# Bias adds of both attention layers moved from GPSIMD into the Vector engine's eviction, with a four-deep input ring

A Trainium2 kernel in raw Bass, reviewed for correctness before it was run.

## The reference

~~~python
import numpy as np
import jax
import jax.numpy as jnp
def _softmax(x, axis=-1):
    return jax.nn.softmax(x, axis=axis)
def _gelu(x):
    return jax.nn.gelu(x, approximate=True)
def _silu(x):
    return jax.nn.silu(x)
def _sigmoid(x):
    return jax.nn.sigmoid(x)
def _layernorm(x, axis=-1, eps=1e-05):
    m = jnp.mean(x, axis=axis, keepdims=True)
    v = jnp.var(x, axis=axis, keepdims=True)
    return (x - m) / jnp.sqrt(v + eps)
def _scatter_add(tgt, idx, src, axis=0):
    return tgt.at[idx].add(src)
def _segment_sum(src, seg, n):
    return jax.ops.segment_sum(src, seg, n)
kernel_name = 'mk_conv_seq_d2_conv_nchw512_r4_6c5825'
def setup_inputs(seed: int=0):
    np.random.seed(seed)
    _w = jnp.asarray
    def _rec_inputs():
        import jax
        import jax.numpy as jnp
        _gk = jax.random.key(seed)
        x = -0.0003929 + 0.9999 * jax.random.normal(jax.random.fold_in(_gk, 1), (32, 128, 32, 32), jnp.float32)
        return x
    x = _rec_inputs()
    def _L0_conv_setup():
        import jax, jax.numpy as jnp
        import numpy as np
        GROUPS = 32
        EPS = 1e-05
        def _group_norm(x, w, b):
            B, C, H, W = x.shape
            xg = x.reshape(B, GROUPS, C // GROUPS, H, W)
            mean = xg.mean(axis=(2, 3, 4), keepdims=True)
            var = xg.var(axis=(2, 3, 4), keepdims=True)
            xg = (xg - mean) * jax.lax.rsqrt(var + EPS)
            return xg.reshape(B, C, H, W) * w[None, :, None, None] + b[None, :, None, None]
        key = jax.random.key(seed)
        ks = jax.random.split(key, 7)
        B, C, H, W = (32, 128, 32, 32)
        x = jax.random.normal(ks[0], (B, C, H, W), dtype=jnp.float32)
        gn_w = jnp.ones((C,), dtype=jnp.float32)
        gn_b = jnp.zeros((C,), dtype=jnp.float32)
        qkv_w = jax.random.normal(ks[1], (3 * C, C), dtype=jnp.float32) * C ** (-0.5)
        qkv_b = jax.random.normal(ks[2], (3 * C,), dtype=jnp.float32) * 0.02
        proj_w = jax.random.normal(ks[3], (C, C), dtype=jnp.float32) * C ** (-0.5)
        proj_b = jax.random.normal(ks[4], (C,), dtype=jnp.float32) * 0.02
        return {'x': x, 'gn_w': gn_w, 'gn_b': gn_b, 'qkv_w': qkv_w, 'qkv_b': qkv_b, 'proj_w': proj_w, 'proj_b': proj_b}
    _L0_conv_all = _L0_conv_setup()
    _L0_conv_in = {k: v for k, v in _L0_conv_all.items() if k in ('gn_w', 'gn_b', 'qkv_w', 'qkv_b', 'proj_w', 'proj_b')}
    del _L0_conv_all
    def _L1_conv_setup():
        import jax, jax.numpy as jnp
        import numpy as np
        B, C, H, W = (4, 128, 16, 16)
        CQK = C // 8
        key = jax.random.key(seed)
        ks = jax.random.split(key, 8)
        s = 0.05
        return {'x': jax.random.normal(ks[0], (B, C, H, W), dtype=jnp.float32), 'Wq': jax.random.normal(ks[1], (CQK, C), dtype=jnp.float32) * s, 'bq': jax.random.normal(ks[2], (CQK,), dtype=jnp.float32) * s, 'Wk': jax.random.normal(ks[3], (CQK, C), dtype=jnp.float32) * s, 'bk': jax.random.normal(ks[4], (CQK,), dtype=jnp.float32) * s, 'Wv': jax.random.normal(ks[5], (C, C), dtype=jnp.float32) * s, 'bv': jax.random.normal(ks[6], (C,), dtype=jnp.float32) * s, 'gamma': jax.random.normal(ks[7], (1,), dtype=jnp.float32)}
    _L1_conv_all = _L1_conv_setup()
    _L1_conv_in = {k: v for k, v in _L1_conv_all.items() if k in ('Wq', 'bq', 'Wk', 'bk', 'Wv', 'bv', 'gamma')}
    del _L1_conv_all
    return {'x': x, 'L0_conv_gn_w': _L0_conv_in['gn_w'], 'L0_conv_gn_b': _L0_conv_in['gn_b'], 'L0_conv_qkv_w': _L0_conv_in['qkv_w'], 'L0_conv_qkv_b': _L0_conv_in['qkv_b'], 'L0_conv_proj_w': _L0_conv_in['proj_w'], 'L0_conv_proj_b': _L0_conv_in['proj_b'], 'L1_conv_Wq': _L1_conv_in['Wq'], 'L1_conv_bq': _L1_conv_in['bq'], 'L1_conv_Wk': _L1_conv_in['Wk'], 'L1_conv_bk': _L1_conv_in['bk'], 'L1_conv_Wv': _L1_conv_in['Wv'], 'L1_conv_bv': _L1_conv_in['bv'], 'L1_conv_gamma': _L1_conv_in['gamma']}
def reference(x, L0_conv_gn_w, L0_conv_gn_b, L0_conv_qkv_w, L0_conv_qkv_b, L0_conv_proj_w, L0_conv_proj_b, L1_conv_Wq, L1_conv_bq, L1_conv_Wk, L1_conv_bk, L1_conv_Wv, L1_conv_bv, L1_conv_gamma):
    import jax
    import jax.numpy as jnp
    def _L0_conv_ref(x, gn_w, gn_b, qkv_w, qkv_b, proj_w, proj_b):
        import jax, jax.numpy as jnp
        import numpy as np
        GROUPS = 32
        EPS = 1e-05
        def _group_norm(x, w, b):
            B, C, H, W = x.shape
            xg = x.reshape(B, GROUPS, C // GROUPS, H, W)
            mean = xg.mean(axis=(2, 3, 4), keepdims=True)
            var = xg.var(axis=(2, 3, 4), keepdims=True)
            xg = (xg - mean) * jax.lax.rsqrt(var + EPS)
            return xg.reshape(B, C, H, W) * w[None, :, None, None] + b[None, :, None, None]
        B, C, H, W = x.shape
        h = _group_norm(x, gn_w, gn_b).reshape(B, C, H * W)
        qkv = jnp.einsum('oc,bcn->bon', qkv_w, h) + qkv_b[None, :, None]
        q, k, v = jnp.split(qkv, 3, axis=1)
        scale = C ** (-0.5)
        attn = jax.nn.softmax(jnp.einsum('bcn,bcm->bnm', q, k) * scale, axis=-1)
        h = jnp.einsum('bcm,bnm->bcn', v, attn)
        h = jnp.einsum('oc,bcn->bon', proj_w, h) + proj_b[None, :, None]
        return x + h.reshape(B, C, H, W)
    def _L1_conv_ref(x, Wq, bq, Wk, bk, Wv, bv, gamma):
        import jax, jax.numpy as jnp
        import numpy as np
        B, C, H, W = (4, 128, 16, 16)
        CQK = C // 8
        b, c, h, w = x.shape
        hw = h * w
        q = jnp.einsum('bchw,dc->bdhw', x, Wq) + bq[None, :, None, None]
        k = jnp.einsum('bchw,dc->bdhw', x, Wk) + bk[None, :, None, None]
        v = jnp.einsum('bchw,dc->bdhw', x, Wv) + bv[None, :, None, None]
        q = q.reshape(b, -1, hw)
        k = k.reshape(b, -1, hw)
        v = v.reshape(b, -1, hw)
        attn = jax.nn.softmax(jnp.einsum('bdi,bdj->bij', q, k), axis=-1)
        out = jnp.einsum('bcj,bij->bci', v, attn).reshape(b, c, h, w)
        return gamma[0] * out + x
    def _gn(v, G=32, eps=1e-05):
        B_, C_, H_, W_ = v.shape
        g = v.reshape(B_, G, C_ // G, H_, W_)
        m = jnp.mean(g, axis=(2, 3, 4), keepdims=True)
        s = jnp.var(g, axis=(2, 3, 4), keepdims=True)
        return ((g - m) / jnp.sqrt(s + eps)).reshape(v.shape)
    def _ln_c(v, eps=1e-06):
        m = jnp.mean(v, axis=1, keepdims=True)
        s = jnp.var(v, axis=1, keepdims=True)
        return (v - m) / jnp.sqrt(s + eps)
    def _ln_t(v, eps=1e-05):
        m = jnp.mean(v, axis=-1, keepdims=True)
        s = jnp.var(v, axis=-1, keepdims=True)
        return (v - m) / jnp.sqrt(s + eps)
    def _to_tokens(v):
        B_, C_, H_, W_ = v.shape
        return v.reshape(B_, C_, H_ * W_).transpose(0, 2, 1)
    def _from_tokens(t, like):
        B_, C_, H_, W_ = like.shape
        return t.transpose(0, 2, 1).reshape(B_, C_, H_, W_)
    x = _L0_conv_ref(x, L0_conv_gn_w, L0_conv_gn_b, L0_conv_qkv_w, L0_conv_qkv_b, L0_conv_proj_w, L0_conv_proj_b)
    x = _L1_conv_ref(x, L1_conv_Wq, L1_conv_bq, L1_conv_Wk, L1_conv_bk, L1_conv_Wv, L1_conv_bv, L1_conv_gamma)
    return x
_drawn_inputs = setup_inputs
def setup_inputs(seed=0):
    import zlib
    import numpy as np
    out = dict(_drawn_inputs(seed))
    spreads = {'L0_conv_gn_w': (1.0, 0.2), 'L0_conv_gn_b': (0.0, 0.1)}
    factors = {'L0_conv_proj_b': 2.794,
     'L1_conv_Wq': 8.0,
     'L1_conv_bq': 8.0,
     'L1_conv_Wk': 8.0,
     'L1_conv_bk': 8.0,
     'L1_conv_Wv': 8.0,
     'L1_conv_bv': 8.0}
    for name, (base, spread) in spreads.items():
        noise = np.random.default_rng([zlib.crc32(name.encode()), seed]).standard_normal(out[name].shape)
        drawn = base * np.exp(spread * noise) if base else spread * noise
        out[name] = jnp.asarray(drawn.astype(out[name].dtype))
    for name, factor in factors.items():
        out[name] = (out[name] * factor).astype(out[name].dtype)
    return out
~~~

## The kernel before

This version passed the check below.

Parts that the change does not touch are left out, as marked.

~~~python
from contextlib import ExitStack
import math
import concourse.bass as bass
from concourse import mybir
F32 = mybir.dt.float32
F16 = mybir.dt.float16
ALU = mybir.AluOpType
ACT = mybir.ActivationFunctionType
AX = mybir.AxisListType
IMAGES = 32
C = 128
N = 1024
HALF = 512
TILES = N // C
PER_HALF = TILES // 2
CQK = C // 8
GROUP = C // 32
EPS = 1e-5
W_UP = 64.0
P_UP = 4096.0
BN = 6
RING = 4
ROWS = 3
VW = C + 2
GN_STEPS = 7
ROOT_STEPS = 4
K_SIDE, Q_SIDE = 1, 0
PARTS = (K_SIDE, K_SIDE, Q_SIDE, Q_SIDE)
TURNED = (slice(0, C), slice(C, 2 * C))
X_BUFS = 3
PAIRED = 2
SWING, ATTEND, ADD = (1, 0), 3, 4
FIRST_SLOT = -16
SETUP_QK, SETUP_V, SETUP_FOLD, SETUP_QK1, SET_UP = -8, -5, (0, 1), 2, 3
BIASED = -6
def start0(n):
    return n * TILES // 2 if n < PAIRED else (n - PAIRED // 2) * TILES
def start1(n):
    early = start0(PAIRED) + 1 + n * TILES
    return early if n < IMAGES - PAIRED else start1(IMAGES - PAIRED - 1) + TILES + (n - IMAGES + PAIRED) * TILES // 2
LAST_SLOT = start1(IMAGES - 1) + TILES // 2 + ADD
class Tile:
    def __init__(self, layer, n, t, lane, slot):
        self.layer, self.n, self.t, self.lane, self.slot = layer, n, t, lane, slot
        self.p = n % 2
# ... lines 46 to 58 left out
LANES = [tiles_of_lane(lane) for lane in range(2)]
TILE_AT = [{tile.slot: tile for tile in tiles} for tiles in LANES]
class Steps:
    def __init__(self, *parts, first={}):
        steps = [(offset(n) if callable(offset) else start0(n) + offset, n, part)
                 for n in range(IMAGES) for part, offset in enumerate(first.get(n, parts))]
        steps.sort(key=lambda step: step[0])
        self.number = {step[1:]: i + 1 for i, step in enumerate(steps)}
        self.slots = {}
        for slot, n, part in steps:
            self.slots.setdefault(slot, []).append((Image(n), part))
    def at(self, slot):
        return self.slots.get(slot, [])
    def count(self, n, part):
        return self.number[n, part]
class Image:
    def __init__(self, n):
        self.n, self.p = n, n % 2
    def at_least(self, n):
        return self.n >= n
LOADS = Steps(-16, first={3: (-13,)})
STATS = Steps(-12, -11, first={1: (-11, -11), 2: (-11, -11)})
GN = Steps(-10, -9)
ROOT, H_FULL = Steps(-8, first={1: (-9,), 2: (-6,)}), Steps(-7, first={1: (-8,), 2: (-5,)})
H_HEAD, H_TAIL = Steps(-7, first={2: (-5,)}), Steps(-6, first={1: (-7,), 2: (-4,)})
X_BIAS = Steps(-5, first={0: (2,), 1: (1,), 2: (0,), 3: (-4,)})
QK = Steps(-5, -4, -3, 0, first={0: (-5, -4, -3, -1), 1: (-4, -3, -2, -1), 2: (-4, -3, -2, 0)})
QK_SPLIT = Steps(-4, -3, -2, 1, first={0: (-5, -4, -3, -1), 1: (-3, -2, -1, 0), 2: (-3, -2, -1, 1)})
H_TAIL_FIRST = -6
V_SLOTS = {0: (1, 2), 1: (-1, 0)}
QK1_SLOTS = {0: (6, 7), 1: (8, 11), IMAGES - 1: (10, 11)}
V1_SLOTS = {0: (10, 11), 1: (9, 10), IMAGES - 1: (13, 14)}
V, QK1, V1 = (0, 1), (2, 3), (4, 5)
W = Steps(0, 1, 11, 15, 12, 14,
          first={n: V_SLOTS.get(n, (0, 1)) + QK1_SLOTS.get(n, (11, 15)) + V1_SLOTS.get(n, (12, 14))
                 for n in (0, 1, IMAGES - 1)})
QK1_COPY = Steps(12, 16, first={n: tuple(slot + 1 for slot in QK1_SLOTS[n]) for n in QK1_SLOTS})
X1_BIAS = Steps(15, first={0: (9,), IMAGES - 1: (12,)})
STORE = Steps(lambda n: start1(n) + 9, lambda n: start1(n) + 13,
              first={n: (lambda n: start1(n) + 6, lambda n: start1(n) + 8)
                     for n in range(IMAGES - PAIRED, IMAGES)})
def every_slot(body, first, end=LAST_SLOT + 1):
    for slot in range(first, end):
        body(slot)
def build(nc, x, gn_w, gn_b, qkv_w, qkv_b, proj_w, proj_b, Wq, bq, Wk, bk, Wv, bv, gamma, out):
    ctx = ExitStack()
    with ctx:
        def sb(name, shape, dt=F32):
            return ctx.enter_context(nc.sbuf_tensor(name, shape, dt))
        def ps(name, shape):
            return ctx.enter_context(nc.psum_tensor(name, shape, F32))
        def sem(name):
            return ctx.enter_context(nc.semaphore(name))
# ... lines 112 to 124 left out
        gnw = sb("gnw", [C, 1])
        gnb = sb("gnb", [C, 1])
        b_q = sb("b_q", [C, 1])
        b_k = sb("b_k", [C, 1])
        b_v = sb("b_v", [C, 1])
        b_proj = sb("b_proj", [C, 1])
        bias0 = sb("bias0", [C, 1])
        b1_qk = sb("b1_qk", [C, 2])
        b1_masked = sb("b1_masked", [C, 2])
        masks = sb("masks", [C, 2])
        mask_parts = sb("mask_parts", [C, 4])
        b1_v = sb("b1_v", [C, 1])
        gam = sb("gam", [C, 1])
        gam_bv = sb("gam_bv", [C, 1])
        x_raw = sb("x_raw", [C, X_BUFS, N])
        xb = sb("xb", [C, 2, N])
        stats = sb("stats", [C, 2, BN])
        mv = sb("mv", [C, 2])
        minus_half = sb("minus_half", [C, 1])
        warm = sb("warm", [C, 1])
        gs = sb("gs", [C, 8])
        h32 = sb("h32", [C, N])
        h_head = sb("h_head", [C, 2, N], F16)
        h_tail = sb("h_tail", [C, 2, N], F16)
        qk32 = sb("qk32", [C, 2, 2, HALF])
        qk_head = sb("qk_head", [C, 2, 2, N], F16)
        qk_tail = sb("qk_tail", [C, 2, 2, N], F16)
        v_head = sb("v_head", [C, 2, TILES, VW], F16)
        v_tail = sb("v_tail", [C, 2, TILES, C], F16)
        x1 = sb("x1", [C, 2, N])
        x1b = sb("x1b", [C, 2, N])
        qk1 = sb("qk1", [C, 2, 3, HALF], F16)
        qk1_masked = sb("qk1_masked", [C, HALF], F16)
        v1_head = sb("v1_head", [C, 2, TILES, VW], F16)
        v1_tail = sb("v1_tail", [C, 2, TILES, C], F16)
        y = sb("y", [C, 2, HALF])
        prob = sb("prob", [C, 2, N])
        rows = [sb(f"rows{l}", [C, ROWS, 2, N], F16) for l in range(2)]
        nmax = [sb(f"nmax{l}", [C, TILES]) for l in range(2)]
        ebias = sb("ebias", [C, TILES])
        rinv = [sb(f"rinv{l}", [C, TILES]) for l in range(2)]
        normal = [sb(f"normal{l}", [C, C]) for l in range(2)]
        pt = [sb(f"pt{l}", [C, RING, 2 * TILES, C], F16) for l in range(2)]
        scores = [ps(f"scores{l}", [C, N]) for l in range(2)]
        mixed = [ps(f"mixed{l}", [C, HALF]) for l in range(2)]
        bank_t, bank_w = (ps(f"bank_{b}", [C, HALF]) for b in "tw")
# ... lines 171 to 174 left out
        gn_loaded = sem("gn_loaded")
        waited = sem("waited")
        waited_dve = sem("waited_dve")
        waited_sp = sem("waited_sp")
        consts_made = sem("consts_made")
        setup_pe = sem("setup_pe")
        setup_dve = sem("setup_dve")
        x_loaded = [sem(f"x_loaded{b}") for b in range(X_BUFS)]
        y_stored = [sem(f"y_stored{h}") for h in range(2)]
        gn_dve = sem("gn_dve")
        gn_pe = sem("gn_pe")
        gn_root = sem("gn_root")
        h32_done = sem("h32_done")
        h_head_done = sem("h_head_done")
        h_tail_done = sem("h_tail_done")
        x_biased = sem("x_biased")
        qk_made = sem("qk_made")
        qk_out = sem("qk_out")
        qk_headed = sem("qk_headed")
        qk_tailed = sem("qk_tailed")
        v_headed = sem("v_headed")
        w_made = sem("w_made")
        w_tailed = sem("w_tailed")
        qk1_headed = sem("qk1_headed")
        qk1_copied = sem("qk1_copied")
        v1_headed = sem("v1_headed")
        x1_done = sem("x1_done")
        x1_biased = sem("x1_biased")
        y_done = sem("y_done")
        scored = [sem(f"scored{l}") for l in range(2)]
        maxed = [sem(f"maxed{l}") for l in range(2)]
        ebiased = sem("ebiased")
        exped = [sem(f"exped{l}") for l in range(2)]
        inverted = [sem(f"inverted{l}") for l in range(2)]
        normed = [sem(f"normed{l}") for l in range(2)]
        turned = [sem(f"turned{l}") for l in range(2)]
        row_headed = [sem(f"row_headed{l}") for l in range(2)]
        row_tailed = [sem(f"row_tailed{l}") for l in range(2)]
        swung = [[sem(f"swung{l}_{r}") for r in range(RING)] for l in range(2)]
        attended = [sem(f"attended{l}") for l in range(2)]
        block = ctx.enter_context(nc.Block())
        B_LOADS, B1_LOADS, W_LOADS = 6, 16, 4
        DVE_QK, DVE_B_Q, DVE_V, DVE_FOLD, DVE_BIAS, DVE_QK1, DVE_ALL = 4, 5, 8, 10, 11, 12, 20
# ... lines 218 to 226 left out
        def _(sp):
            col = lambda v: v.rearrange("(p a) -> p a", a=1)
            def load_first(n):
                sp.dma_start(x_raw[:, n, :], x_img[n]).then_inc(x_loaded[n], 16)
            def swing(tile):
                l, i = tile.lane, tile.i
# ... lines 233 to 238 left out
                                       rows[l][:, i % ROWS, :, :].rearrange("p s n -> p (s n)")
                                       ).then_inc(swung[l][i % RING], 16)
            def body(slot):
                if tile := TILE_AT[0].get(slot - SWING[0]):
                    swing(tile)
                if tile := TILE_AT[1].get(slot - SWING[1]):
                    swing(tile)
            load_first(0)
            for j in range(3):
                sp.dma_start(w_qkv[:, j, :], qkv_w[j * C:(j + 1) * C, :]).then_inc(w_qkv_loaded, 16)
            load_first(1)
            for dst, src in ((w_proj[:, :], proj_w), (w1_v[:, :], Wv), (w1_qk[0:CQK, :], Wq),
                             (w1_qk[CQK:2 * CQK, :], Wk)):
                sp.dma_start(dst, src).then_inc(w_loaded, 16)
            load_first(2)
            for h in range(2):
                for r in range(8):
                    src = bk if (r < 4) == (h == 0) else bq
                    sp.dma_start(b1_qk[r * CQK:(r + 1) * CQK, h:h + 1], col(src)).then_inc(b1_loaded, 16)
            every_slot(body, 0)
            for h in range(2):
                sp.wait_ge(y_stored[h], 16 * IMAGES)
        @block.gpsimd
        def _(pool):
            nc.gpsimd.memset(ident[:, :], 0.0).then_inc(consts_made, 1)
            nc.gpsimd.memset(group_mean[:, :], 1.0 / GROUP).then_inc(consts_made, 1)
            pool.wait_ge(consts_made, 2)
            nc.gpsimd.affine_select(out=ident[:, :], in_=ident[:, :], compare_op=ALU.not_equal, fill=1.0,
                                    base=0, pattern=[[-1, C]], channel_multiplier=1).then_inc(consts_made, 1)
            gm = group_mean[:, :].rearrange("p (g e) -> p g e", e=GROUP)
            nc.gpsimd.affine_select(out=gm, in_=gm, compare_op=ALU.is_ge, fill=0.0, base=0,
                                    pattern=[[-GROUP, C // GROUP], [0, GROUP]],
                                    channel_multiplier=1).then_inc(consts_made, 1)
            nc.gpsimd.memset(minus_half[:, :], -0.5).then_inc(consts_made, 1)
            pool.wait_ge(consts_made, 5)
            nc.gpsimd.affine_select(out=gm, in_=gm, compare_op=ALU.is_ge, fill=0.0, base=GROUP - 1,
                                    pattern=[[GROUP, C // GROUP], [0, GROUP]],
                                    channel_multiplier=-1).then_inc(consts_made, 1)
            nc.gpsimd.memset(v_head[:, :, :, C:VW], 1.0).then_inc(consts_made, 1)
            nc.gpsimd.memset(v1_head[:, :, :, C:VW], 1.0).then_inc(consts_made, 1)
            def stand_apart():
                pool.sem_inc(waited, 1)
            def head_row0(tile):
                pool.wait_ge(exped[0], tile.i + 1)
                stand_apart()
                if early := rows_before(tile):
                    pool.wait_ge(swung[0][early.i % RING], swings(early))
                    stand_apart()
                nc.gpsimd.tensor_scalar(rows[0][:, tile.i % ROWS, 0, :], prob[:, tile.i % 2, :], 1.0, 1.0, ALU.mult,
                                        ALU.mult).then_inc(row_headed[0], 1)
            def tail_row0(tile):
                pool.wait_ge(row_headed[0], tile.i + 1)
                nc.gpsimd.tensor_tensor(rows[0][:, tile.i % ROWS, 1, :], prob[:, tile.i % 2, :],
                                        rows[0][:, tile.i % ROWS, 0, :], ALU.subtract).then_inc(row_tailed[0], 1)
            def gn_root_out(im):
                s = im.n * ROOT_STEPS
                if im.n == 0:
                    pool.wait_ge(gn_loaded, 32)
                    stand_apart()
                if im.at_least(1):
                    pool.wait_ge(h_head_done, im.n)
                    stand_apart()
                pool.wait_ge(gn_dve, im.n * GN_STEPS + GN_STEPS)
                nc.gpsimd.tensor_tensor(gs[:, 3:4], gs[:, 6:7], minus_half[:, :],
                                        ALU.pow).then_inc(gn_root, 1)
                pool.wait_ge(gn_root, s + 1)
                nc.gpsimd.tensor_tensor(gs[:, 4:5], gs[:, 3:4], gnw[:, :], ALU.mult).then_inc(gn_root, 1)
                pool.wait_ge(gn_root, s + 2)
                nc.gpsimd.tensor_tensor(gs[:, 7:8], gs[:, 0:1], gs[:, 4:5], ALU.mult).then_inc(gn_root, 1)
                pool.wait_ge(gn_root, s + 3)
                nc.gpsimd.tensor_tensor(gs[:, 5:6], gnb[:, 0:1], gs[:, 7:8], ALU.subtract).then_inc(gn_root, 1)
            def h_full(im):
                pool.wait_ge(gn_root, im.n * ROOT_STEPS + ROOT_STEPS)
                stand_apart()
                nc.gpsimd.tensor_scalar(h32[:, :], x_raw[:, im.n % X_BUFS, :], gs[:, 4:5], gs[:, 5:6], ALU.mult,
                                        ALU.add).then_inc(h32_done, 1)
            def h_tail_out(im):
                pool.wait_ge(h_head_done, im.n + 1)
                pool.wait_ge(h32_done, im.n + 1)
                nc.gpsimd.tensor_tensor(h_tail[:, im.p, :], h32[:, :], h_head[:, im.p, :],
                                        ALU.subtract).then_inc(h_tail_done, 1)
            def x_bias(im):
                if im.n == 0:
                    pool.wait_ge(setup_dve, DVE_BIAS)
                if im.at_least(2):
                    pool.wait_ge(x1_done, im.n * TILES - TILES)
                    stand_apart()
                nc.gpsimd.tensor_scalar(xb[:, im.p, :], x_raw[:, im.n % X_BUFS, :], bias0[:, 0:1], 1.0, ALU.add,
                                        ALU.mult).then_inc(x_biased, 1)
            def x1_bias(im):
                pool.wait_ge(x1_done, im.n * TILES + TILES)
                stand_apart()
                if im.at_least(2):
                    pool.wait_ge(y_done, im.n * TILES - TILES)
                    stand_apart()
                nc.gpsimd.tensor_scalar(x1b[:, im.p, :], x1[:, im.p, :], gam_bv[:, 0:1], 1.0,
                                        ALU.add, ALU.mult).then_inc(x1_biased, 1)
            def qk_split(im, j):
                s, h = PARTS[j], j % 2
                part = (slice(None), im.p, s, slice(h * HALF, (h + 1) * HALF))
                pool.wait_ge(qk_out, QK.count(im.n, j))
                stand_apart()
                if im.n == 1 and j == 0:
                    pool.wait_ge(qk_tailed, 4)
                    stand_apart()
                nc.gpsimd.tensor_scalar(qk_head[part], qk32[:, s, h, :], 1.0, 1.0, ALU.mult,
                                        ALU.mult).then_inc(qk_headed, 1)
                pool.wait_ge(qk_headed, QK_SPLIT.count(im.n, j))
                nc.gpsimd.tensor_tensor(qk_tail[part], qk32[:, s, h, :], qk_head[part],
                                        ALU.subtract).then_inc(qk_tailed, 1)
            def body(slot):
                for im, _ in ROOT.at(slot):
                    gn_root_out(im)
                for im, _ in H_FULL.at(slot):
                    h_full(im)
                for im, _ in H_TAIL.at(slot):
                    if im.n:
                        h_tail_out(im)
                for im, _ in X1_BIAS.at(slot):
                    x1_bias(im)
                for im, _ in X_BIAS.at(slot):
                    x_bias(im)
                for im, j in QK_SPLIT.at(slot):
                    if im.n:
                        qk_split(im, j)
                if tile := TILE_AT[0].get(slot):
                    head_row0(tile)
                    tail_row0(tile)
            every_slot(body, FIRST_SLOT)
        @block.scalar
        def _(act):
            col = lambda v: v.rearrange("(p a) -> p a", a=1)
            def exponent0(tile):
                act.wait_ge(ebiased, tile.i + 1)
                if tile.i >= 2:
                    act.wait_ge(row_tailed[0], tile.i - 1)
                nc.scalar.activation(prob[:, tile.i % 2, :], scores[0][:, :], ACT.Exp,
                                     bias=ebias[:, tile.i % TILES:tile.i % TILES + 1], scale=1.0).then_inc(exped[0], 1)
            def exponent1(tile):
                act.wait_ge(maxed[1], tile.i + 1)
                nc.scalar.activation(scores[1][:, :], scores[1][:, :], ACT.Exp,
                                     bias=nmax[1][:, tile.i % TILES:tile.i % TILES + 1],
                                     scale=1.0).then_inc(exped[1], 1)
            def head_row1(tile):
                if early := rows_before(tile):
                    act.wait_ge(swung[1][early.i % RING], swings(early))
                act.wait_ge(exped[1], tile.i + 1)
                nc.scalar.activation(rows[1][:, tile.i % ROWS, 0, :], scores[1][:, :], ACT.Copy,
                                     scale=P_UP).then_inc(row_headed[1], 1)
            def load_x(im):
                act.wait_ge(x_biased, im.n - X_BUFS + 1)
                act.wait_ge(h32_done, im.n - X_BUFS + 1)
                act.wait_ge(h_head_done, im.n - X_BUFS + 1)
                act.dma_start(x_raw[:, im.n % X_BUFS, :], x_img[im.n]).then_inc(x_loaded[im.n % X_BUFS], 16)
            def store_y(im, h):
                act.wait_ge(y_done, im.n * TILES + PER_HALF * (h + 1))
                act.dma_start(out_img[im.n, :, h * HALF:(h + 1) * HALF], y[:, h, :]).then_inc(y_stored[h], 16)
            def norm(tile):
                l = tile.lane
                act.wait_ge(inverted[l], tile.i + 1)
                nc.scalar.activation(normal[l][:, :], mixed[l][:, 0:C], ACT.Copy,
                                     scale=rinv[l][:, tile.i % TILES:tile.i % TILES + 1]).then_inc(normed[l], 1)
            def qk_copy_out(im, j):
                s, h = PARTS[j], j % 2
                act.wait_ge(qk_made, QK.count(im.n, j))
                if im.at_least(1):
                    act.wait_ge(qk_tailed, QK_SPLIT.count(im.n - 1, j))
                bias, scale = (b_q, C ** -0.5 / W_UP) if s == Q_SIDE else (b_k, 1.0 / W_UP)
                nc.scalar.activation(qk32[:, s, h, :], qk_bank(im, j), ACT.Identity, bias=bias[:, 0:1],
                                     scale=scale).then_inc(qk_out, 1)
            def qk1_mask_out(im, h):
                act.wait_ge(w_made, W.count(im.n, QK1[h]))
                nc.scalar.activation(qk1_masked[:, :], bank_w[:, :], ACT.Identity, bias=b1_masked[:, h:h + 1],
                                     scale=masks[:, h:h + 1]).then_inc(qk1_headed, 1)
            def qk1_copy(im, h):
                act.wait_ge(w_tailed, W.count(im.n, QK1[h]))
                queries, copy = ((slice(64, 128), slice(0, 64)), (slice(0, 64), slice(64, 128)))[h]
                nc.scalar.activation(qk1[copy, im.p, 2, :], qk1[queries, im.p, h, :],
                                     ACT.Copy).then_inc(qk1_copied, 1)
            def h_head_out(im):
                act.wait_ge(gn_root, im.n * ROOT_STEPS + ROOT_STEPS)
                if im.at_least(2):
                    act.wait_ge(w_made, W.count(im.n - 2, V[1]))
                nc.scalar.activation(h_head[:, im.p, :], x_raw[:, im.n % X_BUFS, :], ACT.Identity, bias=gs[:, 5:6],
                                     scale=gs[:, 4:5]).then_inc(h_head_done, 1)
            def v_head_out(im, h):
                act.wait_ge(w_made, W.count(im.n, V[h]))
                nc.scalar.activation(v_head[:, im.p, PER_HALF * h:PER_HALF * (h + 1), 0:C],
                                     bank_w[:, :].rearrange("p (t c) -> p t c", c=C), ACT.Copy,
                                     scale=1.0 / W_UP).then_inc(v_headed, 1)
            def v1_head_out(im, h):
                act.wait_ge(w_made, W.count(im.n, V1[h]))
                nc.scalar.activation(v1_head[:, im.p, PER_HALF * h:PER_HALF * (h + 1), 0:C],
                                     bank_w[:, :].rearrange("p (t c) -> p t c", c=C),
                                     ACT.Copy).then_inc(v1_headed, 1)
            def body(slot):
# ... lines 435 to 458 left out
                for im, h in STORE.at(slot):
                    store_y(im, h)
            act.dma_start(gnw[:, :], col(gn_w)).then_inc(gn_loaded, 16)
            act.dma_start(gnb[:, :], col(gn_b)).then_inc(gn_loaded, 16)
            for dst, src in ((b_q, col(qkv_b[0:C])), (b_k, col(qkv_b[C:2 * C])),
                             (b_v, col(qkv_b[2 * C:3 * C])), (b_proj, col(proj_b)), (b1_v, col(bv)),
                             (gam, col(gamma).partition_broadcast(C))):
                act.dma_start(dst[:, :], src).then_inc(b_loaded, 16)
            act.wait_ge(consts_made, 8)
            nc.scalar.activation(warm[:, :], minus_half[:, :], ACT.Exp)
            every_slot(body, FIRST_SLOT, BIASED)
            act.wait_ge(b_loaded, 16 * B_LOADS)
            act.wait_ge(setup_dve, DVE_B_Q)
            every_slot(body, BIASED, SET_UP)
            act.wait_ge(b1_loaded, 16 * B1_LOADS)
            act.wait_ge(setup_dve, DVE_ALL)
            every_slot(body, SET_UP)
        @block.vector
        def _(dve):
# ... lines 478 to 482 left out
            def exp_bias(tile):
                at = slice(tile.i % TILES, tile.i % TILES + 1)
                dve.wait_ge(maxed[0], tile.i + 1)
                nc.vector.tensor_scalar(ebias[:, at], nmax[0][:, at], math.log(P_UP), 1.0,
                                        ALU.add, ALU.mult).then_inc(ebiased, 1)
            def invert(tile):
                l = tile.lane
                dve.wait_ge(attended[l], tile.i + 1)
                nc.vector.reciprocal(rinv[l][:, tile.i % TILES:tile.i % TILES + 1],
                                     mixed[l][:, C:C + 1]).then_inc(inverted[l], 1)
            def tail_row1(tile):
                dve.wait_ge(row_headed[1], tile.i + 1)
                nc.vector.scalar_tensor_tensor(out=rows[1][:, tile.i % ROWS, 1, :], in0=scores[1][:, :], scalar=P_UP,
                                               in1=rows[1][:, tile.i % ROWS, 0, :], op0=ALU.mult,
                                               op1=ALU.subtract).then_inc(row_tailed[1], 1)
            def x1_out(tile):
                n, t, cols = tile.n, tile.t, slice(tile.t * C, (tile.t + 1) * C)
                if t == 0:
                    dve.wait_ge(x_biased, n + 1)
                    if n >= 2:
                        dve.wait_ge(x1_biased, n - 1)
                nc.vector.tensor_tensor(x1[:, tile.p, cols], bank_t[:, TURNED[tile.lane]], xb[:, tile.p, cols],
                                        ALU.add).then_inc(x1_done, 1)
            def y_out(tile):
                n, t, cols = tile.n, tile.t, slice(tile.t * C, (tile.t + 1) * C)
                h = t // PER_HALF
                if t == 0:
                    dve.wait_ge(x1_biased, n + 1)
                if t % PER_HALF == 0 and n >= 1:
                    dve.wait_ge(y_stored[h], n * 16)
                nc.vector.tensor_tensor(y[:, h, (t % PER_HALF) * C:(t % PER_HALF + 1) * C],
                                        bank_t[:, TURNED[tile.lane]], x1b[:, tile.p, cols],
                                        ALU.add).then_inc(y_done, 1)
            def gn_first(im, h):
                if h == 0:
                    dve.wait_ge(x_loaded[im.n % X_BUFS], 16 * (im.n // X_BUFS) + 16)
                nc.vector.bn_stats(stats[:, h, :], x_raw[:, im.n % X_BUFS, h * HALF:(h + 1) * HALF]).then_inc(gn_dve, 1)
                if h == 1:
                    dve.wait_ge(gn_dve, im.n * GN_STEPS + 2)
                    dve.sem_inc(waited_dve, 1)
                    nc.vector.bn_aggr(mv[:, :], stats[:, :, :]).then_inc(gn_dve, 1)
            def gn_second(im):
                s = im.n * GN_STEPS
                dve.wait_ge(gn_dve, s + 3)
                if im.at_least(1):
                    dve.wait_ge(gn_root, im.n * ROOT_STEPS)
                dve.wait_ge(gn_pe, im.n * 2 + 1)
                mean = bank_t[:, 0:1]
# ... lines 531 to 533 left out
                nc.vector.tensor_scalar(gs[:, 2:3], gs[:, 1:2], gs[:, 1:2], mv[:, 1:2],
                                        ALU.mult, ALU.add).then_inc(gn_dve, 1)
            def gn_third(im):
                dve.wait_ge(gn_pe, im.n * 2 + 2)
                nc.vector.tensor_scalar(gs[:, 6:7], bank_t[:, 1:2], EPS, 1.0, ALU.add,
                                        ALU.mult).then_inc(gn_dve, 1)
            def qk1_tail_out(im, h):
                dve.wait_ge(qk1_headed, im.n * 2 + h + 1)
# ... lines 542 to 569 left out
            def setup_qk():
                dve.wait_ge(setup_pe, 2)
                for i, j in enumerate((K_SIDE, Q_SIDE)):
                    turned_w = mixed[0][:, j * C:(j + 1) * C]
                    nc.vector.tensor_scalar(w_head[:, j, :], turned_w, W_UP, 1.0,
                                            ALU.mult, ALU.mult).then_inc(setup_dve, 1)
                    dve.wait_ge(setup_dve, 2 * i + 1)
                    nc.vector.scalar_tensor_tensor(out=w_tail[:, j, :], in0=turned_w, scalar=W_UP,
                                                   in1=w_head[:, j, :], op0=ALU.mult,
                                                   op1=ALU.subtract).then_inc(setup_dve, 1)
                dve.wait_ge(b_loaded, 16 * B_LOADS)
                nc.vector.tensor_scalar(b_q[:, :], b_q[:, :], C ** -0.5, 1.0, ALU.mult,
                                        ALU.mult).then_inc(setup_dve, 1)
            def setup_v():
                dve.wait_ge(setup_pe, 4)
                nc.vector.tensor_copy(w_vproj_t[:, :], mixed[1][:, 0:C]).then_inc(setup_dve, 1)
                nc.vector.tensor_scalar(w1_v_t[:, :], mixed[1][:, C:2 * C], gam[:, 0:1], 1.0, ALU.mult,
                                        ALU.mult).then_inc(setup_dve, 1)
                nc.vector.tensor_tensor(gam_bv[:, :], gam[:, :], b1_v[:, :], ALU.mult).then_inc(setup_dve, 1)
            def setup_fold():
                dve.wait_ge(setup_pe, 7)
                nc.vector.tensor_scalar(w_head[:, 2, :], mixed[1][:, 2 * C:3 * C], W_UP, 1.0,
                                        ALU.mult, ALU.mult).then_inc(setup_dve, 1)
                dve.wait_ge(setup_dve, DVE_FOLD - 1)
                nc.vector.scalar_tensor_tensor(out=w_tail[:, 2, :], in0=mixed[1][:, 2 * C:3 * C],
                                               scalar=W_UP, in1=w_head[:, 2, :], op0=ALU.mult,
                                               op1=ALU.subtract).then_inc(setup_dve, 1)
                nc.vector.tensor_tensor(bias0[:, :], mixed[0][:, 3 * C:3 * C + 1], b_proj[:, :],
                                        ALU.add).then_inc(setup_dve, 1)
            def setup_qk1():
                for h in range(2):
                    for r in range(8):
                        src = 2 * C + (CQK if (r < 4) == (h == 0) else 0)
                        done = nc.vector.tensor_copy(w1_qk_t[:, h, r * CQK:(r + 1) * CQK],
                                                     mixed[0][:, src:src + CQK])
                done.then_inc(setup_dve, 1)
                dve.wait_ge(consts_made, 8)
                low, high = ident[:, 0:64], ident[:, 64:128]
                odd = lambda v: v.rearrange("p (g e) -> p g e", e=32)[:, :, CQK:2 * CQK]
                for j, cells in enumerate((odd(low), high[:, 32:64], low[:, 32:64], odd(high))):
                    axes = AX.XY if j in (0, 3) else AX.X
                    nc.vector.tensor_reduce(mask_parts[:, j:j + 1], cells, axes, ALU.add).then_inc(setup_dve, 1)
                dve.wait_ge(setup_dve, DVE_QK1 + 4)
                for h in range(2):
                    nc.vector.tensor_tensor(masks[:, h:h + 1], mask_parts[:, 2 * h:2 * h + 1],
                                            mask_parts[:, 2 * h + 1:2 * h + 2], ALU.add).then_inc(setup_dve, 1)
                dve.wait_ge(setup_dve, DVE_QK1 + 6)
                dve.wait_ge(b1_loaded, 16 * B1_LOADS)
                for h in range(2):
                    nc.vector.tensor_tensor(b1_masked[:, h:h + 1], masks[:, h:h + 1], b1_qk[:, h:h + 1],
                                            ALU.mult).then_inc(setup_dve, 1)
            def body(slot):
                if tile := TILE_AT[1].get(slot):
# ... lines 623 to 662 left out
        def _(pe):
# ... lines 664 to 671 left out
            def score0(tile, h):
                p, t, into = tile.p, tile.t, scores[tile.lane]
                if h == 0:
                    scores_free(tile)
                    if t % PER_HALF < 2:
                        pe.wait_ge(qk_tailed, max(QK_SPLIT.count(tile.n, j) for j in range(3 if t < PER_HALF else 4)))
                ns, cols = slice(t * C, (t + 1) * C), slice(h * HALF, (h + 1) * HALF)
                done = split_product(into[:, cols],
# ... lines 680 to 710 left out
            def adds_done(slot):
                for lane in TILE_AT:
                    if tile := lane.get(slot - ADD):
                        pe.wait_ge((x1_done, y_done)[tile.layer], tile.n * TILES + tile.t + 1)
            def evicted_here(slot):
                for im, j in QK.at(slot):
# ... lines 717 to 719 left out
            def back(tile):
                l = tile.lane
                pe.wait_ge(normed[l], tile.i + 1)
                nc.tensor.transpose(bank_t[:, TURNED[l]], normal[l][:, :], ident[:, :]).then_inc(turned[l], 1)
            def bank_t_read():
                if made["qk"]:
# ... lines 726 to 733 left out
            def qk_project(im, j):
# ... lines 735 to 744 left out
                split_product(qk_bank(im, j), w_head[:, s, :], w_tail[:, s, :],
                              h_head[:, im.p, cols], h_tail[:, im.p, cols]).then_inc(qk_made, 1)
            def v_project(im, h):
                pe.wait_ge(h_tail_done, im.n + 1)
                pe.wait_ge(h_head_done, im.n + 1)
                if im.n == 0:
                    pe.wait_ge(qk_out, 4)
                    pe.wait_ge(setup_dve, DVE_FOLD)
                bank_w_read()
                for j in range(PER_HALF):
# ... lines 755 to 758 left out
            def qk1_project(im, h):
                pe.wait_ge(x1_done, im.n * TILES + PER_HALF * (h + 1))
                bank_w_read()
                mm(bank_w[:, :], w1_qk_t[:, h, :], x1[:, im.p, h * HALF:(h + 1) * HALF],
                   start=True, stop=True).then_inc(w_made, 1)
            def v1_project(im, h):
                pe.wait_ge(x1_done, im.n * TILES + PER_HALF * (h + 1))
                bank_w_read()
                for j in range(PER_HALF):
# ... lines 768 to 840 left out
_INS = ['x', 'L0_conv_gn_w', 'L0_conv_gn_b', 'L0_conv_qkv_w', 'L0_conv_qkv_b', 'L0_conv_proj_w',
        'L0_conv_proj_b', 'L1_conv_Wq', 'L1_conv_bq', 'L1_conv_Wk', 'L1_conv_bk', 'L1_conv_Wv',
        'L1_conv_bv', 'L1_conv_gamma']
def kernel(**inputs):
# ... lines 845 to 850 left out
    for name in _INS:
        a = _np.ascontiguousarray(inputs[name])
        arrays[f"in_{name}_dram"] = a
        args.append(nc.dram_tensor(f"in_{name}_dram", a.shape, _mybir.dt.from_np(a.dtype), kind="ExternalInput").ap())
    out = nc.dram_tensor("out_dram", inputs['x'].shape, _mybir.dt.float32, kind="ExternalOutput").ap()
# ... lines 856 to 859 left out
~~~

## The change

The change removes the two full-image bias passes on GPSIMD, which produced `xb` = x + bias0 and `x1b` = x1 + gamma·bv. `x1_out` and `y_out` now add the per-partition bias and the residual in one `scalar_tensor_tensor` as they evict the transposed attention output from PSUM. `x_raw` must then live until layer 0's last add, so its ring grows to four images. Image 3 is loaded up front, and later loads wait on `x1_done`. Two SBUF buffers and two semaphores go away, and GPSIMD is left with more time for the splits.

~~~diff
--- before.py
+++ after.py
@@ -26,9 +26,9 @@
 ROOT_STEPS = 4
 K_SIDE, Q_SIDE = 1, 0
 PARTS = (K_SIDE, K_SIDE, Q_SIDE, Q_SIDE)
 TURNED = (slice(0, C), slice(C, 2 * C))
-X_BUFS = 3
+X_BUFS = 4
 PAIRED = 2
 SWING, ATTEND, ADD = (1, 0), 3, 4
 FIRST_SLOT = -16
 SETUP_QK, SETUP_V, SETUP_FOLD, SETUP_QK1, SET_UP = -8, -5, (0, 1), 2, 3
@@ -75,14 +75,13 @@
     def __init__(self, n):
         self.n, self.p = n, n % 2
     def at_least(self, n):
         return self.n >= n
-LOADS = Steps(-16, first={3: (-13,)})
+LOADS = Steps(-16)
 STATS = Steps(-12, -11, first={1: (-11, -11), 2: (-11, -11)})
 GN = Steps(-10, -9)
 ROOT, H_FULL = Steps(-8, first={1: (-9,), 2: (-6,)}), Steps(-7, first={1: (-8,), 2: (-5,)})
 H_HEAD, H_TAIL = Steps(-7, first={2: (-5,)}), Steps(-6, first={1: (-7,), 2: (-4,)})
-X_BIAS = Steps(-5, first={0: (2,), 1: (1,), 2: (0,), 3: (-4,)})
 QK = Steps(-5, -4, -3, 0, first={0: (-5, -4, -3, -1), 1: (-4, -3, -2, -1), 2: (-4, -3, -2, 0)})
 QK_SPLIT = Steps(-4, -3, -2, 1, first={0: (-5, -4, -3, -1), 1: (-3, -2, -1, 0), 2: (-3, -2, -1, 1)})
 H_TAIL_FIRST = -6
 V_SLOTS = {0: (1, 2), 1: (-1, 0)}
@@ -92,9 +91,8 @@
 W = Steps(0, 1, 11, 15, 12, 14,
           first={n: V_SLOTS.get(n, (0, 1)) + QK1_SLOTS.get(n, (11, 15)) + V1_SLOTS.get(n, (12, 14))
                  for n in (0, 1, IMAGES - 1)})
 QK1_COPY = Steps(12, 16, first={n: tuple(slot + 1 for slot in QK1_SLOTS[n]) for n in QK1_SLOTS})
-X1_BIAS = Steps(15, first={0: (9,), IMAGES - 1: (12,)})
 STORE = Steps(lambda n: start1(n) + 9, lambda n: start1(n) + 13,
               first={n: (lambda n: start1(n) + 6, lambda n: start1(n) + 8)
                      for n in range(IMAGES - PAIRED, IMAGES)})
 def every_slot(body, first, end=LAST_SLOT + 1):
@@ -136,9 +134,8 @@
         b1_v = sb("b1_v", [C, 1])
         gam = sb("gam", [C, 1])
         gam_bv = sb("gam_bv", [C, 1])
         x_raw = sb("x_raw", [C, X_BUFS, N])
-        xb = sb("xb", [C, 2, N])
         stats = sb("stats", [C, 2, BN])
         mv = sb("mv", [C, 2])
         minus_half = sb("minus_half", [C, 1])
         warm = sb("warm", [C, 1])
@@ -151,9 +148,8 @@
         qk_tail = sb("qk_tail", [C, 2, 2, N], F16)
         v_head = sb("v_head", [C, 2, TILES, VW], F16)
         v_tail = sb("v_tail", [C, 2, TILES, C], F16)
         x1 = sb("x1", [C, 2, N])
-        x1b = sb("x1b", [C, 2, N])
         qk1 = sb("qk1", [C, 2, 3, HALF], F16)
         qk1_masked = sb("qk1_masked", [C, HALF], F16)
         v1_head = sb("v1_head", [C, 2, TILES, VW], F16)
         v1_tail = sb("v1_tail", [C, 2, TILES, C], F16)
@@ -186,9 +182,8 @@
         gn_root = sem("gn_root")
         h32_done = sem("h32_done")
         h_head_done = sem("h_head_done")
         h_tail_done = sem("h_tail_done")
-        x_biased = sem("x_biased")
         qk_made = sem("qk_made")
         qk_out = sem("qk_out")
         qk_headed = sem("qk_headed")
         qk_tailed = sem("qk_tailed")
@@ -198,9 +193,8 @@
         qk1_headed = sem("qk1_headed")
         qk1_copied = sem("qk1_copied")
         v1_headed = sem("v1_headed")
         x1_done = sem("x1_done")
-        x1_biased = sem("x1_biased")
         y_done = sem("y_done")
         scored = [sem(f"scored{l}") for l in range(2)]
         maxed = [sem(f"maxed{l}") for l in range(2)]
         ebiased = sem("ebiased")
@@ -250,8 +244,9 @@
             for dst, src in ((w_proj[:, :], proj_w), (w1_v[:, :], Wv), (w1_qk[0:CQK, :], Wq),
                              (w1_qk[CQK:2 * CQK, :], Wk)):
                 sp.dma_start(dst, src).then_inc(w_loaded, 16)
             load_first(2)
+            load_first(3)
             for h in range(2):
                 for r in range(8):
                     src = bk if (r < 4) == (h == 0) else bq
                     sp.dma_start(b1_qk[r * CQK:(r + 1) * CQK, h:h + 1], col(src)).then_inc(b1_loaded, 16)
@@ -316,24 +311,8 @@
                 pool.wait_ge(h_head_done, im.n + 1)
                 pool.wait_ge(h32_done, im.n + 1)
                 nc.gpsimd.tensor_tensor(h_tail[:, im.p, :], h32[:, :], h_head[:, im.p, :],
                                         ALU.subtract).then_inc(h_tail_done, 1)
-            def x_bias(im):
-                if im.n == 0:
-                    pool.wait_ge(setup_dve, DVE_BIAS)
-                if im.at_least(2):
-                    pool.wait_ge(x1_done, im.n * TILES - TILES)
-                    stand_apart()
-                nc.gpsimd.tensor_scalar(xb[:, im.p, :], x_raw[:, im.n % X_BUFS, :], bias0[:, 0:1], 1.0, ALU.add,
-                                        ALU.mult).then_inc(x_biased, 1)
-            def x1_bias(im):
-                pool.wait_ge(x1_done, im.n * TILES + TILES)
-                stand_apart()
-                if im.at_least(2):
-                    pool.wait_ge(y_done, im.n * TILES - TILES)
-                    stand_apart()
-                nc.gpsimd.tensor_scalar(x1b[:, im.p, :], x1[:, im.p, :], gam_bv[:, 0:1], 1.0,
-                                        ALU.add, ALU.mult).then_inc(x1_biased, 1)
             def qk_split(im, j):
                 s, h = PARTS[j], j % 2
                 part = (slice(None), im.p, s, slice(h * HALF, (h + 1) * HALF))
                 pool.wait_ge(qk_out, QK.count(im.n, j))
@@ -353,12 +332,8 @@
                     h_full(im)
                 for im, _ in H_TAIL.at(slot):
                     if im.n:
                         h_tail_out(im)
-                for im, _ in X1_BIAS.at(slot):
-                    x1_bias(im)
-                for im, _ in X_BIAS.at(slot):
-                    x_bias(im)
                 for im, j in QK_SPLIT.at(slot):
                     if im.n:
                         qk_split(im, j)
                 if tile := TILE_AT[0].get(slot):
@@ -385,9 +360,9 @@
                 act.wait_ge(exped[1], tile.i + 1)
                 nc.scalar.activation(rows[1][:, tile.i % ROWS, 0, :], scores[1][:, :], ACT.Copy,
                                      scale=P_UP).then_inc(row_headed[1], 1)
             def load_x(im):
-                act.wait_ge(x_biased, im.n - X_BUFS + 1)
+                act.wait_ge(x1_done, (im.n - X_BUFS + 1) * TILES)
                 act.wait_ge(h32_done, im.n - X_BUFS + 1)
                 act.wait_ge(h_head_done, im.n - X_BUFS + 1)
                 act.dma_start(x_raw[:, im.n % X_BUFS, :], x_img[im.n]).then_inc(x_loaded[im.n % X_BUFS], 16)
             def store_y(im, h):
@@ -495,25 +470,20 @@
                 nc.vector.scalar_tensor_tensor(out=rows[1][:, tile.i % ROWS, 1, :], in0=scores[1][:, :], scalar=P_UP,
                                                in1=rows[1][:, tile.i % ROWS, 0, :], op0=ALU.mult,
                                                op1=ALU.subtract).then_inc(row_tailed[1], 1)
             def x1_out(tile):
-                n, t, cols = tile.n, tile.t, slice(tile.t * C, (tile.t + 1) * C)
-                if t == 0:
-                    dve.wait_ge(x_biased, n + 1)
-                    if n >= 2:
-                        dve.wait_ge(x1_biased, n - 1)
-                nc.vector.tensor_tensor(x1[:, tile.p, cols], bank_t[:, TURNED[tile.lane]], xb[:, tile.p, cols],
-                                        ALU.add).then_inc(x1_done, 1)
+                cols = slice(tile.t * C, (tile.t + 1) * C)
+                nc.vector.scalar_tensor_tensor(out=x1[:, tile.p, cols], in0=bank_t[:, TURNED[tile.lane]],
+                                               scalar=bias0[:, 0:1], in1=x_raw[:, tile.n % X_BUFS, cols],
+                                               op0=ALU.add, op1=ALU.add).then_inc(x1_done, 1)
             def y_out(tile):
                 n, t, cols = tile.n, tile.t, slice(tile.t * C, (tile.t + 1) * C)
                 h = t // PER_HALF
-                if t == 0:
-                    dve.wait_ge(x1_biased, n + 1)
                 if t % PER_HALF == 0 and n >= 1:
                     dve.wait_ge(y_stored[h], n * 16)
-                nc.vector.tensor_tensor(y[:, h, (t % PER_HALF) * C:(t % PER_HALF + 1) * C],
-                                        bank_t[:, TURNED[tile.lane]], x1b[:, tile.p, cols],
-                                        ALU.add).then_inc(y_done, 1)
+                nc.vector.scalar_tensor_tensor(out=y[:, h, (t % PER_HALF) * C:(t % PER_HALF + 1) * C],
+                                               in0=bank_t[:, TURNED[tile.lane]], scalar=gam_bv[:, 0:1],
+                                               in1=x1[:, tile.p, cols], op0=ALU.add, op1=ALU.add).then_inc(y_done, 1)
             def gn_first(im, h):
                 if h == 0:
                     dve.wait_ge(x_loaded[im.n % X_BUFS], 16 * (im.n // X_BUFS) + 16)
                 nc.vector.bn_stats(stats[:, h, :], x_raw[:, im.n % X_BUFS, h * HALF:(h + 1) * HALF]).then_inc(gn_dve, 1)
~~~

## The check

The check is the build for the chip, then a run in the instruction-level simulator with its race detector on. The run must end, and the outputs must be finite and agree with the reference within bounds. The ways it can end:

A. it passes
B. a data race: two accesses to the same memory (SBUF, PSUM or DRAM) that nothing orders, a PSUM bank conflict among them
C. a semaphore race: a wait that different increments can meet, or an increment or clear that is not ordered with a wait and can change what the wait sees
D. deadlock or hang: instructions wait on each other for ever, whether the build finds the cycle, the simulator stops, or the run times out
E. NaN or inf turns up in an output or on the way
F. wrong values: finite, but they differ from the reference by more than the check allows
G. a read of memory that was never written or still holds another tile's data, or an access out of bounds
H. the build refuses the kernel: no space, an operand or instruction that the hardware rules do not allow, or a check of the builder such as low-precision accumulation
I. the chip stops the program with an error

## The review, before the run

**x_raw.** Readers are `bn_stats` (DVE), `h_full` (Pool), `h_head_out` (ACT) and now `x1_out` (DVE).
- `load_x` waits `x1_done >= (im.n - X_BUFS + 1) * TILES`, which is all eight tiles of image n-4. It also waits `h32_done` and `h_head_done`. The `bn_stats` read is covered through `gn_dve`, `gn_root` and `h32_done`.
- Slots: load 4 is at slot 8 and image 0's adds are at 4..7. Load 5 is at 16 and image 1's adds are at 8..11. Load 6 is at 24 and image 2's adds are at 12..19. No wait points forward, so there is no deadlock.
- `x1_out` needs the load to have landed. DVE already waited on `x_loaded` in `gn_first` for that image.
- Image 3 is loaded by `load_first(3)` into a fresh buffer. The guard that skips early `LOADS` is not shown. It must exist for images 0..2 and presumably uses `X_BUFS`.

**bias0 and gam_bv.** DVE now reads what DVE wrote. The Trainium skill's VectorE page says same-engine program order does not make such a read safe. `setup_qk1` (slot 2) waits `setup_dve` >= 16, past bias0's count of 11 and gam_bv's count of 8. The first `x1_out` is at slot 4. Safe.

**Instruction form.** There is one PSUM input (`bank_t`), one SBUF tensor and one SBUF scalar. All are fp32 and start at partition 0. The Trainium skill's PSUM page allows one PSUM tensor input per Vector instruction. `tail_row1` already uses `scalar_tensor_tensor` with one PSUM and one SBUF tensor input. SBUF use falls by 12 KiB per partition.

**Waits dropped from Pool and DVE.** Other hazards do not lean on them. `h_tail` reuse is ordered through `h_head_done`, which follows `w_made`. `qk_head` reuse is ordered through `qk_out`, which follows `qk_made`. PE reads of `x1` precede the next overwrite through the in-order PE and `turned`.

**x1: least trust.** The buffer is still `x1 = sb("x1", [C, 2, N])`, indexed by `tile.p` = n % 2. Before, `x1_bias` copied x1(n) into `x1b` at `start0(n) + 15`, and `x1_out` of image n+2 waited on `x1_biased`. `y_out` read the copy, so x1(n) was dead by then. Now `y_out` reads `x1[:, tile.p, cols]` itself, so x1(n) must live until layer 1's adds.

The slots follow from the code:
- `start0(n+2)` = (n+1)·8 = 8n+8. With `ADD` = 4, `x1_out(n+2, t)` runs at slot 8n+12+t.
- For n < 30, `start1(n)` = `start0(2) + 1 + 8n` = 8n+9. So `y_out(n, t)` runs at slot 8n+13+t.

Images n and n+2 share a parity, and tile t uses the same columns. Each x1 block is therefore overwritten one slot before its reader arrives. For n = 0, slot 12 writes image 2's tile 0 into `x1[:, 0, 0:128]`, and slot 13 adds that block to image 0's attention output.

The hidden tile table should not alter this. `adds_done` uses the same `slot - ADD` for both lanes, and the `STORE` offsets (+9 and +13) match adds at `start1 + 4..11`. The old schedule agrees: `x1_bias(n)` sat at `start0(n) + 15` and waited for y(n-2), which ends at `start0(n) + 12`. That is after x1(n) begins to be written at `start0(n) + 4`.

Images 0..29 therefore come out as gamma·attention(n) + gamma·bv + x1(n+2). Only images 30 and 31 escape. The values are finite, and the residual belongs to another random image, so the error is of order one.

**Would the race detector speak first?** The writer and the late reader are both on DVE, write first. PE must see the earlier add (`adds_done`) before it reuses `bank_t`, and `y_out` follows a `turned` count issued after that. The wrong read is thus an ordered read. No wait is unmeetable, so the run ends. The layer-1 projections read x1(n) before it is overwritten, so nothing turns into NaN.

Chances: A 3%, B 6%, C 1%, D 2%, E 0.5%, F 86%, G 0.5%, H 0.5%, I 0.5%.

Forecast: F

## The result

The version gave wrong values.

~~~text
output 0 (32, 128, 32, 32): relative error 1.305e+00 (under 2e-2 is asked for); farthest at (3, 76, 5, 18): 5.533679008483887 for -1.869620680809021
~~~

## Why

**The fault.** The change makes `y_out` read the layer-0 result itself (`in1=x1[:, tile.p, cols]`) instead of the copy `x1b`. It leaves the buffer at two images, `x1 = sb("x1", [C, 2, N])`, indexed by n % 2. Image n's x1 must now survive until its layer-1 add, but image n+2 writes the same half earlier.

The slots follow from printed lines, if the unprinted tile table gives one tile per slot outside the paired images and the unprinted part of the Vector loop adds at `ADD` = 4, as `adds_done` does.
- `start0(n+2)` is 8n+8, so `x1_out` for image n+2, tile t, is at slot 8n+12+t.
- For n < 30, `start1(n)` is 8n+9, so `y_out` for image n, tile t, is at slot 8n+13+t.

Both are on the Vector engine and use the same parity and columns. Each 128-column block is therefore replaced one slot before it is read. Images 0 to 29 receive their own layer-1 attention plus image n+2's residual; images 30 and 31 have no successor to overwrite them.

In the version before, `x1_bias` copied x1(n) into `x1b` at `start0(n) + 15` (+9 for image 0, +12 for the last image). The wait `dve.wait_ge(x1_biased, n - 1)` in `x1_out` held image n+2 back until that copy was made. The change removes the copy and the wait together, and nothing takes over their duty.

**The message.** The farthest element is (3, 76, 5, 18). Pixel 5·32+18 = 178 lies in tile 1. Image 5's add on tile 1 is at slot 32+4+1 = 37; image 3's layer-1 add on tile 1 is at 33+4+1 = 38. The block then holds image 5's x1.

If the relative error is a ratio of norms, swapping residuals of equal size and no correlation in 30 of 32 images gives √(2·30/32) = 1.37 times the ratio of residual size to output size. The 1.305 fits an output slightly larger than the residual. The norm and that ratio are not printed, so this supports the account but does not prove it.

No race was reported. Writer and late reader are on one engine, write first. The PE wait in `adds_done` on `(x1_done, y_done)[tile.layer]` lies on the path to a later transpose, which `y_out` needs. The read is ordered, only of the wrong image.

**Repair.** None is shown. The smallest the evidence supports, not run, is a three-image `x1` indexed by n % 3 in `x1_out`, `y_out`, `qk1_project`, `v1_project` and any other user.
- Image n+3 then writes tile t at slot 8n+20+t, seven slots after `y_out` reads it.
- The third image costs 4 KiB per partition. Dropping `xb` and `x1b` freed 16 KiB and the deeper `x_raw` took 4 KiB, so it fits within the earlier footprint.

A wait alone would not do. A wait in image n+2's `x1_out` on image n's full `y_done` count would stand in the Vector stream before the `y_out` instructions that raise it, and the engine would hang (not run). Restoring `x1b` and its waits would undo half of the change.

Nothing printed ties the rest of the change to this error: the four-deep `x_raw`, the new `load_x` wait, `load_first(3)`, the removal of `xb`, and the folding of `bias0` and `gam_bv` into the evictions.

**Not settled.** The output names one element, so it does not show images 30 and 31 correct. The tile table, the load guard and part of the Vector loop are not printed. A second, smaller fault could hide under this error.

## On a chip

By the code, yes: the Vector engine's own instruction order writes image n+2's block before image n's add reads it, so a chip would be expected to return the same wrong residuals, and nothing in the printed code would raise an error for it. This rests on the kernel's code alone; no chip run is shown.

## The review in hindsight

The review named the cause and the letter. The deciding step was to ask how long `x1` must live once its copy is gone, and then to put numbers on it: `x1_out(n+2, t)` at slot 8n+12+t against `y_out(n, t)` at 8n+13+t. It checked the second figure, which depends on an unprinted tile table, against the `STORE` offsets and the old `x1_bias` timing.

It also separated wrong values from a race by noting that the early write and the late read are on one engine and ordered. The reported element, in image 3, falls within its forecast range of images 0 to 29. The claim that 30 and 31 escape is not confirmed by the one line of output.

## What to carry to other kernels

When a change removes a copy and lets the consumer read the original, the original inherits the copy's lifetime: recount its buffers from the first write to the new last read. Here one ring, `x_raw`, was deepened for its longer life and the other, `x1`, was not. Treat each deleted wait as a question about which overwrite it held back. A race detector may stay silent when the early overwrite and the late read are ordered, as they are here on one engine with semaphores between; of the checks run here, it was the comparison with the reference that showed the fault.
